# A change to a kernel

A Trainium2 kernel in raw Bass. Each change is traced through the code before it is run; then its result is given, and at the end why.

## The inputs

From the reference program:

~~~python
kernel_name = 'mk_audio_tower_d1_tok_audfeat512_r4_9cf363'
~~~

The reference program's inputs, by name, type and shape:

~~~text
x: float32 [64, 750, 2]
L0_tok_W: float32 [256, 128]
L0_tok_b: float32 [128]
L0_tok_gamma: float32 [128]
L0_tok_beta: float32 [128]
L0_attn_in_proj_w: float32 [384, 128]
L0_attn_in_proj_b: float32 [384]
L0_attn_out_proj_w: float32 [128, 128]
L0_attn_out_proj_b: float32 [128]
L0_attn_t: float32 [8]
L0_ffn_router_w: float32 [16, 128]
L0_ffn_gate_w: float32 [16, 128, 256]
L0_ffn_up_w: float32 [16, 128, 256]
L0_ffn_down_w: float32 [16, 256, 128]
~~~

## The kernel

This version passes the check below. Parts that the changes do not touch are left out, as marked.

~~~python
from contextlib import ExitStack
import numpy as np
import concourse.bass as bass
from concourse import mybir
F32 = mybir.dt.float32
U32 = mybir.dt.uint32
I32 = mybir.dt.int32
ALU = mybir.AluOpType
ACT = mybir.ActivationFunctionType
AX_X = mybir.AxisListType.X
P = 128
B = 64
S = 10
T = S // 2
D = 128
H = 8
DH = D // H
E = 16
F = 256
TOPK = 2
TOK = B * S
CHUNKS = S + 1
WROW = 2 * F + F
MAXB = TOK // P
NOV = (TOK * TOPK - E) // P
BLK = E + 1
ROWS = E * TOK
ROW = D + 2
NBUF = 4
FILL = 10
EPS_TOK = 1e-3
EPS_LN = 1e-5
FAR = -1e30
C_ID = 0
C_TRI = C_ID + P
C_ONE = C_TRI + P
C_HEAD = C_ONE + P
C_IOTA = C_HEAD + (2 * S - 1) * H
C_EBASE = C_IOTA + E
C_PAR = C_EBASE + E
C_DIST = C_PAR + P
C_HALF = C_DIST + T * S
C_THR = C_HALF + T
C_BLK = C_THR + MAXB - 1
C_DST = C_BLK + NOV
C_WQKV = C_DST + TOPK * T
C_WOUT = C_WQKV + 3 * D
C_WROUTE = C_WOUT + D
C_BQKV = C_WROUTE + E
C_END = C_BQKV + 3
# ... lines 51 to 68 left out
def audio_tower(nc, first, rows_d, gb, t_head, table, expert_w, out):
    with ExitStack() as ctx:
        def sb(name, shape, dt=F32):
            return ctx.enter_context(nc.sbuf_tensor(name, shape, dt))
        def sem(name):
            return ctx.enter_context(nc.semaphore(name))
        ps = ctx.enter_context(nc.psum_tensor("ps", [P, 8, 512], F32))
# ... lines 76 to 85 left out
        stats = sb("stats", [P, T, 6])
        mv = sb("mv", [P, T, 2])
        mve = sb("mve", [P, T])
        rstd = sb("rstd", [P, T])
        nmr = sb("nmr", [P, T])
# ... lines 91 to 99 left out
        bias = sb("bias", [2, T, S * H])
        prod = sb("prod", [P, T, S * P])
        sT = sb("sT", [S * H, T, P])
        mx = sb("mx", [P, 2, H])
        sc = sb("sc", [P, 2, S * H])
# ... lines 105 to 112 left out
        h2 = sb("h2", [P, T, D])
        pay = sb("pay", [P, TOPK, T, ROW])
# ... lines 115 to 124 left out
        slotf = sb("slotf", [P, T, TOPK])
        slot = sb("slot", [P, T, TOPK], U32)
        ovm = sb("ovm", [1, E, MAXB - 1])
        nov = sb("nov", [1, E])
# ... lines 129 to 137 left out
        blank = sb("blank", [P, FILL, ROW])
        xs = sb("xs", [P, NBUF, ROW])
        meta = sb("meta", [P, BLK + NOV, 2])
        xsT = sb("xsT", [P, NBUF, P])
        sg = sb("sg", [P, NBUF, F])
        hid = sb("hid", [P, 2, F])
        hidT = sb("hidT", [P, 2, 2, P])
        ys = sb("ys", [P, NBUF, D])
        yi = sb("yi", [P, NBUF], U32)
        yb = sb("yb", [P, T, TOPK, D])
        acc = sb("acc", [P, T, D])
        fin = sb("fin", [P, T, D])
        disp = nc.dram_tensor("disp", [ROWS, ROW], F32).ap()
        ybuf = nc.dram_tensor("ybuf", [TOPK * TOK, D], F32).ap()
        in_first = sem("in_first")
        in_rows = sem("in_rows")
        in_ln = sem("in_ln")
        in_head = sem("in_head")
        in_table = sem("in_table")
# ... lines 157 to 159 left out
        ones_set = sem("ones_set")
# ... lines 161 to 176 left out
        v_ready = sem("v_ready")
# ... lines 178 to 182 left out
        scores_ps = sem("scores_ps")
        sub_ready = sem("sub_ready")
        exp_ready = sem("exp_ready")
        pn_ready = sem("pn_ready")
        pv_ready = sem("pv_ready")
# ... lines 188 to 190 left out
        a_ps = sem("a_ps")
        pl = sem("pl")
        stats_ready = sem("stats_ready")
        nmr_ready = sem("nmr_ready")
        x2_ready = sem("x2_ready")
        h2_ready = sem("h2_ready")
# ... lines 197 to 222 left out
        over_done = sem("over_done")
        yb_in = [sem(f"yb_in{n}") for n in range(2)]
        fin_ready = sem("fin_ready")
        s_out = sem("s_out")
        ident = cst[:, C_ID:C_ID + P]
        outW = cst[:, C_WOUT:C_WOUT + D]
        routeW = cst[:, C_WROUTE:C_WROUTE + E]
        SCORES = (0, 4, 5, 6, 7)
        HEADS, ROUTE = 1, 2
        VALUES = 5
        IDLE = 7
        DISPATCHED = (0, 0, 1, 2, 5, 8, TOPK * T)
        EARLY = 2
        GATE, ROWS_T, HID_T, RESULT = (0, 1, 3, 4), 5, 6, (7, 2)
        FIRST_ROWS = (5, 6, 7)
        HALVES = ((0, 3), (3, T))
        def products(engine, i, a=0, b=S):
            return engine.tensor_tensor(
                prod[:, i, a * P:b * P].rearrange("p (k r b) -> p k r b", k=b - a, r=2),
                qT[:, i * P:(i + 1) * P].rearrange("p (r b) -> p r b", r=2).unsqueeze(1)
                .broadcast_to([P, b - a, 2, B]),
                kT[:, a * B:b * B].rearrange("p (k b) -> p k b", k=b - a).unsqueeze(2)
                .broadcast_to([P, b - a, 2, B]), ALU.mult)
        def weighted_values(engine, i):
            return engine.tensor_tensor(
                prodv[:, i % 2, :].rearrange("p (n d) -> p n d", d=DH),
                v[:, :].rearrange("p (n d) -> p n d", d=DH),
                pn[:, i % 2, :].unsqueeze(2).broadcast_to([P, S * H, DH]), ALU.mult)
        def twice(t):
            return (xnT[:, 2 * t:2 * t + 2, :, :],
                    ps[:, t, P:2 * P].rearrange("p (r b) -> p r b", r=2).unsqueeze(2).broadcast_to([P, 2, 2, B]))
        def stream_ps(t):
            return ps[:, SCORES[t], 3 * P:3 * P + D]
        block = ctx.enter_context(nc.Block())
        @block.sync
        def _(sp):
            sp.dma_start(xw[:, :], first).then_inc(in_first, 16)
            sp.dma_start(headT[:, :], t_head.partition_broadcast(2)).then_inc(in_head, 16)
            sp.wait_ge(s_blank, 2)
            sp.wait_ge(in_table, 16)
            sp.dma_start(disp.rearrange("(p n r) c -> p n (r c)", p=P, r=FILL),
                         blank[:, :, :].rearrange("p r c -> p (r c)").unsqueeze(1)
                         .broadcast_to([P, ROWS // P // FILL, FILL * ROW])).then_inc(s_filled, 16)
            for g in range(0, E, NBUF):
                sp.dma_start(expW[:, g * WROW:(g + NBUF) * WROW],
                             expert_w[:, g * WROW:(g + NBUF) * WROW]).then_inc(in_expert, 16)
            sp.wait_ge(s_disp, 16 * T * TOPK)
            for u in range(NBUF):
                sp.dma_start(xs[:, u, :], disp[u * TOK:u * TOK + P, :]).then_inc(xs_in[u], 16)
            with sp.Fori(1, E // NBUF) as g:
                for u in range(NBUF):
                    row = sp.snap((g * NBUF + u) * TOK)
                    sp.wait_ge(xs_used, g * NBUF + (u - NBUF + 1))
                    sp.dma_start(xs[:, u, :], disp[bass.ds(row, P), :]).then_inc(xs_in[u], 16)
            sp.wait_ge(ctl_ready, 1)
            n_over = sp.value_load(ctl[0:1, 0:1], min_val=0, max_val=NOV)
            row = sp.value_load(ctl[0:1, 1 + NOV:2 + NOV], min_val=0, max_val=ROWS // P - 1) * P
            sp.wait_ge(xs_used, E - NBUF + 1)
            sp.dma_start(xs[:, 0, :], disp[bass.ds(row, P), :]).then_inc(xs_in[0], 16)
            with sp.If(n_over > 1):
                with sp.Fori(1, NOV) as i:
                    with sp.If(i < n_over):
                        row = sp.snap(sp.value_load(ctl[0:1, bass.ds(i + (1 + NOV), 1)],
                                                    min_val=0, max_val=ROWS // P - 1) * P)
                        sp.wait_ge(y_ready, i + E)
                        sp.dma_start(xs[:, 0, :], disp[bass.ds(row, P), :]).then_inc(xs_over, 16)
                        sp.wait_ge(y_over, i * 16)
                        sp.sem_inc(over_done, 1)
            for u in range(NBUF):
                sp.wait_ge(y_out[u], 16 * (E // NBUF + (u == 0)))
            yv = ybuf.rearrange("(t j p) c -> p t j c", j=TOPK, p=P)
            for n, (a, b) in enumerate(HALVES):
                sp.dma_start(yb[:, a:b, :, :], yv[:, a:b, :, :]).then_inc(yb_in[n], 16)
            ov = out.rearrange("b (t r) d -> r b t d", r=2)
            for n, (a, b) in enumerate(HALVES):
                sp.wait_ge(fin_ready, n + 1)
                sp.dma_start(ov[0][:, a:b, :], fin[0:B, a:b, :]).then_inc(s_out, 16)
            sp.wait_ge(s_out, 16 * 4)
        @block.gpsimd
        def _(pool):
            nc.gpsimd.memset(blank[:, :, :], 0.0).then_inc(s_blank, 1)
            pool.wait_ge(s_blank, 1)
            nc.gpsimd.memset(blank[:, :, D:D + 1], float(4 * TOPK * TOK)).then_inc(s_blank, 1)
            pool.wait_ge(in_table, 16)
            def power(n, a, b):
                pool.wait_ge(var_ready, n)
                nc.gpsimd.tensor_tensor(rstd[:, a:b], mve[:, a:b], cst[:, C_HALF + a:C_HALF + b],
                                        ALU.pow).then_inc(rstd_ready, 1)
            for n in range(4):
                power(1 + n, *HALVES[n % 2])
            pool.wait_ge(in_ln, 16)
            pool.wait_ge(h_ready, 2)
            nc.gpsimd.tensor_tensor(hb[:, :, :], h[:, :, :], gbo[:, 2, :].unsqueeze(1).broadcast_to([P, T, D]),
                                    ALU.add).then_inc(hb_ready, 1)
            pool.wait_ge(k_ready, 1)
            pool.wait_ge(q_ready, 1)
            for i in range(EARLY, T):
                products(nc.gpsimd, i).then_inc(prod_ready, 1)
            def weigh(i):
                pool.wait_ge(v_ready, 1)
                pool.wait_ge(pn_ready, i + 1)
                weighted_values(nc.gpsimd, i).then_inc(pv_ready, 1)
            weigh(1)
            def dispatch(t, j):
                if t == 0 and j == 0:
                    pool.wait_ge(s_filled, 16)
                pool.wait_ge(slot_ready, t + 1)
                pool.wait_ge(x2_ready, TOPK * t + j + 1)
                nc.gpsimd.indirect_dma_start(
                    out=disp, out_offset=bass.IndirectOffsetOnAxis(ap=slot[:, t, j:j + 1], axis=0),
                    in_=pay[:, j, t, :], in_offset=None).then_inc(s_disp, 16)
            def scale_and_shift(t):
                pool.wait_ge(stats_ready, t + 1)
                nc.gpsimd.tensor_scalar(mve[:, t:t + 1], mv[:, t, 1:2], EPS_LN, None, ALU.add).then_inc(pl, 1)
                pool.wait_ge(pl, 3 * t + 1)
                nc.gpsimd.tensor_tensor(rstd[:, t:t + 1], mve[:, t:t + 1], cst[:, C_HALF + t:C_HALF + t + 1],
                                        ALU.pow).then_inc(pl, 1)
                pool.wait_ge(pl, 3 * t + 2)
                nc.gpsimd.tensor_scalar(nmr[:, t:t + 1], mv[:, t, 0:1], rstd[:, t:t + 1], -1.0,
                                        ALU.mult, ALU.mult).then_inc(pl, 1)
                pool.wait_ge(pl, 3 * t + 3)
                pool.sem_inc(nmr_ready, 1)
            for j in range(1, T + 2):
                if j <= T:
                    scale_and_shift(j - 1)
                if j + 1 < T:
                    weigh(j + 1)
                for n in range(DISPATCHED[j - 1], DISPATCHED[j]):
                    dispatch(n // TOPK, n % TOPK)
            def scatter(u, done):
                nc.gpsimd.indirect_dma_start(
                    out=ybuf, out_offset=bass.IndirectOffsetOnAxis(ap=yi[:, u:u + 1], axis=0),
                    in_=ys[:, u, :], in_offset=None, bounds_check=TOPK * TOK - 1,
                    oob_is_err=False).then_inc(done, 16)
            with pool.Fori(0, E // NBUF) as g:
                for u in range(NBUF):
                    pool.wait_ge(y_ready, g * NBUF + (u + 1))
                    pool.sem_inc(y_taken, 1)
                    scatter(u, y_out[u])
# ... lines 362 to 371 left out
        def _(act):
            act.wait_ge(tokB_clear, 1)
            act.dma_start(tokB[0:1, :], rows_d).then_inc(in_rows, 16)
            act.dma_start(gbo[:, :, :].rearrange("p a d -> p (a d)"), gb.partition_broadcast(P)).then_inc(in_ln, 16)
            act.dma_start(cst[:, :], table).then_inc(in_table, 16)
            act.wait_ge(ones_set, 1)
            nc.scalar.activation(actw[:, :], ones[0:1, 0:1], ACT.Exp)
            act.wait_ge(in_table, 16)
            for t in range(0, T, 2):
                act.wait_ge(xnT_ps, t + 1)
                nc.scalar.copy(*twice(t)).then_inc(xnT_even, 1)
            act.wait_ge(qk_ps, 1)
            nc.scalar.activation(kT[:, :], ps[:, 0:2, :].rearrange("p a b -> p (a b)")[:, 0:TOK],
                                 ACT.Identity, bias=cst[:, C_BQKV + 1:C_BQKV + 2]).then_inc(k_ready, 1)
            act.wait_ge(v_ps, 1)
            nc.scalar.copy(v[:, :], ps[:, VALUES:VALUES + 3, :].rearrange("p a b -> p (a b)")[:, 0:S * D]
                           ).then_inc(v_ready, 1)
            def exponent(i):
                act.wait_ge(sub_ready, i + 1)
                nc.scalar.activation(ex[:, i % 2, :], sc[:, i % 2, :], ACT.Exp).then_inc(exp_ready, 1)
            def take_scores(i):
                act.wait_ge(sT_ps, i + 1)
                nc.scalar.copy(sT[:, i, :], ps[0:S * H, SCORES[i], P:2 * P]).then_inc(sT_ready, 1)
            take_scores(0)
            exponent(0)
            take_scores(1)
            for j in range(T + 1):
                t = j - 1
                if j + 1 < T:
                    exponent(j + 1)
                if j + 2 < T:
                    take_scores(j + 2)
                if j >= 1:
                    act.wait_ge(nmr_ready, t + 1)
                    for n in range(TOPK):
                        nc.scalar.activation(pay[:, n, t, 0:D], stream_ps(t), ACT.Identity,
                                             bias=nmr[:, t:t + 1], scale=rstd[:, t:t + 1]).then_inc(x2_ready, 1)
                    nc.scalar.copy(h2[:, t, :], stream_ps(t)).then_inc(h2_ready, 1)
                    act.wait_ge(x2T_ps, t + 1)
                    nc.scalar.copy(x2T[:, t, :], ps[:, ROUTE, 0:P]).then_inc(x2T_ready, 1)
                if j < T:
                    act.wait_ge(o_ps, j + 1)
                    nc.scalar.activation(oT[:, j, :], ps[:, HEADS, 0:P], ACT.Identity,
                                         bias=cst[:, C_BQKV + 2:C_BQKV + 3]).then_inc(oT_ready, 1)
                if j >= 1:
                    act.wait_ge(top_ready, t + 1)
                    nc.scalar.activation(ed[:, t:t + 1], top[:, t, 0:1], ACT.Exp, bias=top[:, t, 1:2],
                                         scale=-1.0).then_inc(ed_ready, 1)
            nc.scalar.activation(actw[:, :], ones[0:1, 0:1], ACT.Silu)
            def take_rows(b, src, e, bank=ROWS_T):
                act.wait_ge(xsT_ps, e + 1)
                nc.scalar.copy(xsT[:, b, :], ps[:, bank, 0:P]).then_inc(xsT_ready, 1)
                nc.scalar.copy(meta[:, bass.ds(e, 1), :].rearrange("p a c -> p (a c)"),
                               xs[:, src, D:ROW]).then_inc(xs_used, 1)
            def silu(b, e):
                act.wait_ge(g_ps, e + 1)
                nc.scalar.activation(sg[:, b, :], ps[:, GATE[b], 0:F], ACT.Silu).then_inc(sg_ready, 1)
            AHEAD = 3
            for e in range(AHEAD):
                take_rows(e, e, e, FIRST_ROWS[e])
            with act.Fori(0, E // NBUF - 1) as g:
                for u in range(NBUF):
                    silu(u, g * NBUF + u)
                    take_rows((u + AHEAD) % NBUF, (u + AHEAD) % NBUF, g * NBUF + (u + AHEAD))
            for e in range(E - NBUF, BLK):
                silu(e % NBUF, e)
                if e + AHEAD < BLK:
                    take_rows((e + AHEAD) % NBUF, (e + AHEAD) % NBUF, e + AHEAD)
            n_over = act.value_load(ctl[0:1, 0:1], min_val=0, max_val=NOV)
            with act.If(n_over > 1):
                with act.Fori(1, NOV) as i:
                    with act.If(i < n_over):
                        take_rows(0, 0, i + E)
                        silu(0, i + E)
            ov = out.rearrange("b (t r) d -> r b t d", r=2)
            for n, (a, b) in enumerate(HALVES):
                act.wait_ge(fin_ready, n + 1)
                act.dma_start(ov[1][:, a:b, :], fin[B:P, a:b, :]).then_inc(s_out, 16)
        @block.vector
        def _(dve):
            count = [0]
            def mark(ins):
                count[0] += 1
                ins.then_inc(dv, 1)
                return count[0]
            def need(step):
                dve.wait_ge(dv, step)
# ... lines 459 to 464 left out
            def centre(n, a, b):
                for t in range(a, b):
                    dve.wait_ge(proj_ps, t + 1)
                    got = mark(nc.vector.bn_stats(stats[:, t, :], ps[:, t, 0:D]))
                    if t > a:
                        need(aggregated)
# ... lines 471 to 474 left out
                need(aggregated)
                nc.vector.tensor_scalar(mve[:, a:b], mv[:, a:b, 1], EPS_TOK, None, ALU.add).then_inc(var_ready, 1)
                return mark(nc.vector.scalar_tensor_tensor(pg[:, b - 1, :], ps[:, b - 1, 0:D], mv[:, b - 1, 0:1],
                                                           gbo[:, 0, :], ALU.subtract, ALU.mult))
            def scale(n, a, b, centred):
                dve.wait_ge(rstd_ready, n)
                need(centred)
# ... lines 482 to 491 left out
                need(got)
                nc.vector.tensor_scalar(mve[:, a:b], mv[:, a:b, 1], EPS_LN, None, ALU.add).then_inc(var_ready, 1)
            def normal(n, a, b):
                dve.wait_ge(rstd_ready, n)
                for t in range(a, b):
                    nc.vector.tensor_scalar(xn[:, t, :], h[:, t, :], mv[:, t, 0:1], rstd[:, t:t + 1],
                                            ALU.subtract, ALU.mult).then_inc(xn_ready, 1)
            (a0, b0), (a1, b1) = HALVES
            c0 = centre(1, a0, b0)
# ... lines 501 to 510 left out
            need(mark(nc.vector.scalar_tensor_tensor(sig[:, 1, :], sig[:, 0, :], 2.0, sig[:, 0, :],
                                                     ALU.mult, ALU.mult)))
            need(mark(nc.vector.tensor_scalar(sig[:, 2, :], sig[:, 1, :], 1e-37, None, ALU.max)))
            need(mark(nc.vector.reciprocal(sig[:, 3, :], sig[:, 2, :])))
            dve.wait_ge(in_table, 16)
            need(mark(nc.vector.tensor_tensor(
                bias[:, :, :].rearrange("r t (k h) -> r (t k) h", h=H),
                cst[0:2, C_DIST:C_DIST + T * S].unsqueeze(2).broadcast_to([2, T * S, H]),
                sig[:, 3, :].unsqueeze(1).broadcast_to([2, T * S, H]), ALU.mult)))
            nc.vector.tensor_scalar(bias[:, :, :], bias[:, :, :], FAR, None, ALU.max).then_inc(bias_ready, 1)
            nc.vector.tensor_copy(pay[:, :, :, D], cst[:, C_DST:C_WQKV].rearrange("p (j t) -> p j t", j=TOPK))
            dve.wait_ge(qk_ps, 2)
            nc.vector.tensor_scalar(qT[:, :], ps[:, 2:4, :].rearrange("p a b -> p (a b)")[:, 0:TOK],
                                    cst[:, C_BQKV:C_BQKV + 1], None, ALU.add).then_inc(q_ready, 1)
            dve.wait_ge(k_ready, 1)
            dve.wait_ge(q_ready, 1)
            for i in range(EARLY):
                for a in range(0, S, S // 2):
                    products(nc.vector, i, a, a + S // 2).then_inc(prod_first, 1)
            def minus_max_and_stats(i, t):
                score, add = i < T, 0 <= t < T
                if score:
                    b = i % 2
                    dve.wait_ge(scores_ps, i + 1)
                    s = ps[:, SCORES[i], 0:S * H].rearrange("p (k h) -> p k h", h=H)
                    most = mark(nc.vector.tensor_reduce(mx[:, b, :], s.rearrange("p k h -> p h k"), AX_X, ALU.max))
                    need(most)
                    nc.vector.tensor_tensor(
                        sc[:, b, :].rearrange("p (k h) -> p k h", h=H), s,
                        mx[:, b, :].unsqueeze(1).broadcast_to([P, S, H]), ALU.subtract).then_inc(sub_ready, 1)
                if add:
                    dve.wait_ge(a_ps, t + 1)
                    need(mark(nc.vector.bn_stats(stats[:, t, :], stream_ps(t))))
                    nc.vector.bn_aggr(mv[:, t, :], stats[:, t, :]).then_inc(stats_ready, 1)
            def softmax_and_slots(i, t):
                soft, place = i < T, t >= 0
                if place:
                    dve.wait_ge(ed_ready, t + 1)
                    one = mark(nc.vector.tensor_scalar(ed1[:, t:t + 1], ed[:, t:t + 1], 1.0, None, ALU.add))
                if soft:
                    b = i % 2
                    dve.wait_ge(exp_ready, i + 1)
                    total = mark(nc.vector.tensor_reduce(den[:, b, :], ex[:, b, :].rearrange("p (k h) -> p h k", h=H),
                                                         AX_X, ALU.add))
                if place:
                    need(one)
                    best = mark(nc.vector.reciprocal(pay[:, 0, t, D + 1:ROW], ed1[:, t:t + 1]))
                    dve.wait_ge(rank_ps, t + 1)
                    picked = mark(nc.vector.tensor_tensor(
                        spick[:, t, :, :], oh[:, t, :, :],
                        ps[:, SCORES[t], 2 * P:2 * P + E].unsqueeze(1).broadcast_to([P, TOPK, E]), ALU.mult))
                if soft:
                    need(total)
                    inverse = mark(nc.vector.reciprocal(rden[:, b, :], den[:, b, :]))
                if place:
                    need(best)
                    mark(nc.vector.tensor_tensor(pay[:, 1, t, D + 1:ROW], ed[:, t:t + 1], pay[:, 0, t, D + 1:ROW],
                                                 ALU.mult))
                    need(picked)
                    row = mark(nc.vector.tensor_reduce(slotf[:, t, :], spick[:, t, :, :], AX_X, ALU.add))
                if soft:
                    need(inverse)
                    nc.vector.tensor_tensor(
                        pn[:, b, :].rearrange("p (k h) -> p k h", h=H),
                        ex[:, b, :].rearrange("p (k h) -> p k h", h=H),
                        rden[:, b, :].unsqueeze(1).broadcast_to([P, S, H]), ALU.mult).then_inc(pn_ready, 1)
                if place:
                    mark(nc.vector.tensor_tensor(cum[:, t + 1, :], cum[:, t, :], mask[:, t, :], ALU.add))
                    need(row)
                    nc.vector.tensor_copy(slot[:, t, :], slotf[:, t, :]).then_inc(slot_ready, 1)
            def sum_keys(i):
                nc.vector.tensor_reduce(osum[:, i % 2, :], prodv[:, i % 2, :].rearrange("p (k c) -> p c k", k=S),
                                        AX_X, ALU.add).then_inc(osum_ready, 1)
            def route(i):
                dve.wait_ge(lg_ps, i + 1)
                lg = ps[:, ROUTE, P:P + E]
                nc.vector.max(top[:, i, :], lg).then_inc(top_ready, 1)
                dve.wait_ge(top_ready, i + 1)
                need(mark(nc.vector.max_index(topi[:, i, :], top[:, i, :], lg)))
                need(mark(nc.vector.tensor_copy(idxf[:, i, :], topi[:, i, 0:TOPK])))
                need(mark(nc.vector.tensor_tensor(
                    oh[:, i, :, :], cst[:, C_IOTA:C_IOTA + E].unsqueeze(1).broadcast_to([P, TOPK, E]),
                    idxf[:, i, :].unsqueeze(2).broadcast_to([P, TOPK, E]), ALU.is_equal)))
                nc.vector.tensor_tensor(mask[:, i, :], oh[:, i, 0, :], oh[:, i, 1, :], ALU.add).then_inc(mask_ready, 1)
            minus_max_and_stats(0, -1)
            softmax_and_slots(0, -1)
            for j in range(T + 2):
                minus_max_and_stats(j + 1, j - 1)
                if j == 0:
                    dve.wait_ge(v_ready, 1)
                    dve.wait_ge(pn_ready, 1)
                    weighted = mark(weighted_values(nc.vector, 0))
                softmax_and_slots(j + 1, j - 2)
                if j < T:
                    if j == 0:
                        need(weighted)
                    else:
                        dve.wait_ge(pv_ready, j)
                    sum_keys(j)
                if 1 <= j <= T:
                    route(j - 1)
            dve.wait_ge(cnt_ps, 1)
            cnt = ps[0:1, ROUTE, P + 2 * E:P + 3 * E]
            need(mark(nc.vector.tensor_tensor(ovm[:, :, :], cnt.unsqueeze(2).broadcast_to([1, E, MAXB - 1]),
                                              cst[0:1, C_THR:C_BLK].unsqueeze(1).broadcast_to([1, E, MAXB - 1]),
                                              ALU.is_gt)))
            need(mark(nc.vector.tensor_reduce(nov[:, :], ovm[:, :, :], AX_X, ALU.add)))
            need(mark(nc.vector.tensor_tensor_scan(novi[:, :], cst[0:1, C_ONE:C_ONE + E], nov[:, :], 0.0,
                                                   ALU.mult, ALU.add)))
            mark(nc.vector.tensor_copy(ctl[0:1, 0:1], novi[0:1, E - 1:E]))
            need(mark(nc.vector.tensor_tensor(
                eom[:, :, :], novi[0:1, :].unsqueeze(1).broadcast_to([1, NOV, E]),
                cst[0:1, C_BLK:C_BLK + NOV].unsqueeze(2).broadcast_to([1, NOV, E]), ALU.is_le)))
            mark(nc.vector.tensor_tensor(eov[:, :, :], eom[:, :, :], nov[0:1, :].unsqueeze(1)
                                         .broadcast_to([1, NOV, E]), ALU.mult))
            need(mark(nc.vector.tensor_reduce(eof[:, :], eom[:, :, :], AX_X, ALU.add)))
            mark(nc.vector.tensor_reduce(eob[:, :], eov[:, :, :], AX_X, ALU.add))
            need(mark(nc.vector.tensor_scalar(eof2[:, :], eof[:, :], float(E - 1), None, ALU.min)))
            mark(nc.vector.tensor_copy(ctl[0:1, 1:1 + NOV], eof2[:, :]))
            need(mark(nc.vector.scalar_tensor_tensor(eor[:, :], eof2[:, :], float(MAXB), cst[0:1, C_BLK:C_BLK + NOV],
                                                     ALU.mult, ALU.add)))
            need(mark(nc.vector.tensor_tensor(eor2[:, :], eor[:, :], eob[:, :], ALU.subtract)))
            need(mark(nc.vector.tensor_scalar(eor[:, :], eor2[:, :], 1.0, float(ROWS // P - 1), ALU.add, ALU.min)))
            need(mark(nc.vector.tensor_copy(ctl[0:1, 1 + NOV:], eor[:, :])))
            nc.vector.sem_inc(ctl_ready, 1)
            def gated(b, e):
                dve.wait_ge(sg_ready, e + 1)
                nc.vector.tensor_tensor(hid[:, b % 2, :], sg[:, b, :], ps[:, GATE[b], F:2 * F],
                                        ALU.mult).then_inc(hid_ready, 1)
            def take_hidden(b, e):
                dve.wait_ge(hidT_ps, e + 1)
                nc.vector.tensor_copy(hidT[:, b, :, :].rearrange("p c s -> p (c s)"),
                                      ps[:, HID_T, 0:F]).then_inc(hidT_ready, 1)
            def result(b, u, e):
                dve.wait_ge(y_ps, e + 1)
                nc.vector.tensor_copy(yi[:, u:u + 1], meta[:, bass.ds(e, 1), 0:1].rearrange("p a c -> p (a c)"))
                nc.vector.tensor_scalar(ys[:, u, :], ps[:, RESULT[b], 0:D],
                                        meta[:, bass.ds(e, 1), 1:2].rearrange("p a c -> p (a c)"), None,
                                        ALU.mult).then_inc(y_ready, 1)
# ... lines 650 to 655 left out
            def later(k, e):
                if not (isinstance(e, int) and e + 1 >= BLK):
                    gated((k + 2) % NBUF, e + 1)
                take_hidden((k + 1) % 2, e)
                dve.wait_ge(y_out[k], (e - (k + 1)) * (16 // NBUF))
                result(k % 2, k, e - 1)
# ... lines 662 to 668 left out
            n_over = dve.value_load(ctl[0:1, 0:1], min_val=0, max_val=NOV)
            dve.wait_ge(y_out[1], 16 * (E // NBUF))
            with dve.If(n_over > 1):
                with dve.Fori(1, NOV) as i:
                    with dve.If(i < n_over):
                        gated(0, i + E)
                        take_hidden(0, i + E)
                        result(0, 1, i + E)
            dve.wait_ge(h2_ready, T)
            for n, (a, b) in enumerate(HALVES):
                dve.wait_ge(yb_in[n], 16)
                need(mark(nc.vector.tensor_tensor(acc[:, a:b, :], h2[:, a:b, :], yb[:, a:b, 0, :], ALU.add)))
                nc.vector.tensor_tensor(fin[:, a:b, :], acc[:, a:b, :], yb[:, a:b, 1, :], ALU.add).then_inc(fin_ready, 1)
        @block.tensor
        def _(pe):
            mm = nc.tensor.matmul
            def keep_clock(n):
                for _ in range(n):
                    mm(ps[:, IDLE, 0:P], zeros[:, :], zeros[:, :], start=True, stop=True)
            pe.wait_ge(zeros_set, 1)
            keep_clock(8)
            pe.wait_ge(in_rows, 16)
# ... lines 691 to 703 left out
            def values(k):
                return mm(ps[:, VALUES + k // 4, (k % 4) * D:(k % 4 + 1) * D],
                          xnT[:, k, :, :].rearrange("p r b -> p (r b)"),
                          cst[:, C_WQKV + 2 * D:C_WQKV + 3 * D], start=True, stop=True)
# ... lines 708 to 715 left out
            last.then_inc(v_ps, 1)
            def scores(i, first=0, end=S):
                o = ps[0:S * H, SCORES[i], P:2 * P]
                if first == 0:
                    if i == 0:
                        pe.wait_ge(bias_ready, 1)
                        pe.wait_ge(k_ready, 1)
                    if i == 2:
                        pe.wait_ge(v_ready, 1)
                    mm(o, bias[:, i, :], cst[0:2, C_PAR:C_PAR + P], start=True, stop=False)
                    if i >= EARLY:
                        pe.wait_ge(prod_ready, i + 1 - EARLY)
                for k in range(first, end):
                    if i < EARLY and k % (S // 2) == 0:
                        pe.wait_ge(prod_first, 2 * i + k // (S // 2) + 1)
                    w = C_HEAD + (S - 1 - k) * H
                    last = mm(o, cst[:, w:w + S * H], prod[:, i, k * P:(k + 1) * P], start=False, stop=(k == S - 1))
                if end == S:
                    last.then_inc(sT_ps, 1)
            def scores_T(i):
                pe.wait_ge(sT_ready, i + 1)
                nc.tensor.transpose(ps[:, SCORES[i], 0:S * H], sT[:, i, :],
                                    cst[0:S * H, C_ID:C_ID + S * H]).then_inc(scores_ps, 1)
            def heads_T(i):
                pe.wait_ge(osum_ready, i + 1)
                nc.tensor.transpose(ps[:, HEADS, 0:P], osum[:, i % 2, :], ident).then_inc(o_ps, 1)
            def stream(i):
                if i == 0:
                    pe.wait_ge(hb_ready, 1)
                pe.wait_ge(sub_ready, i + 1)
                mm(stream_ps(i), ident, hb[:, i, :], start=True, stop=False)
            def project(i):
                pe.wait_ge(oT_ready, i + 1)
                mm(stream_ps(i), oT[:, i, :], outW, start=False, stop=True).then_inc(a_ps, 1)
            def normal_T(i):
                pe.wait_ge(x2_ready, TOPK * i + 1)
                nc.tensor.transpose(ps[:, ROUTE, 0:P], pay[:, 0, i, 0:D], ident).then_inc(x2T_ps, 1)
            def logits(i):
                pe.wait_ge(x2T_ready, i + 1)
                mm(ps[:, ROUTE, P:P + E], x2T[:, i, :], routeW, start=True, stop=True).then_inc(lg_ps, 1)
            def first_rows(i):
                pe.wait_ge(h2_ready, i + 1)
                o = ps[:, SCORES[i], 2 * P:2 * P + E]
                mm(o, ones[0:1, :], cst[0:1, C_EBASE:C_EBASE + E], start=True, stop=False)
                if i >= 1:
                    pe.wait_ge(slot_ready, i)
                    mm(o, cst[:, C_ONE:C_ONE + P], cum[:, i, :], start=False, stop=False)
            def ranks(i):
                o = ps[:, SCORES[i], 2 * P:2 * P + E]
                pe.wait_ge(mask_ready, i + 1)
                mm(o, cst[:, C_TRI:C_TRI + P], mask[:, i, :], start=False, stop=True).then_inc(rank_ps, 1)
            scores(0)
            scores(1, 0, 4)
            scores_T(0)
            scores(1, 4, S)
            scores(2, 0, 4)
            scores_T(1)
            scores(2, 4, S)
            scores(3)
            for j in range(T + 1):
                if j < T:
                    stream(j)
                if j >= 1:
                    normal_T(j - 1)
                if j < T:
                    heads_T(j)
                if j + 2 < T:
                    scores_T(j + 2)
                if j >= 1:
                    logits(j - 1)
                if j < T:
                    project(j)
                if j >= 1:
                    first_rows(j - 1)
                    ranks(j - 1)
                if j == 0:
                    scores(4)
            pe.wait_ge(slot_ready, T)
            mm(ps[:, ROUTE, P + 2 * E:P + 3 * E], cst[:, C_ONE:C_ONE + P], cum[:, T, :],
               start=True, stop=True).then_inc(cnt_ps, 1)
            keep_clock(16)
            pe.wait_ge(in_expert, 16 * (E // NBUF))
            def rows_T(src, e, landed, count, bank=ROWS_T):
                pe.wait_ge(landed, count)
                nc.tensor.transpose(ps[:, bank, 0:P], xs[:, src, 0:D], ident).then_inc(xsT_ps, 1)
            def gate_up(b, e, w):
                pe.wait_ge(xsT_ready, e + 1)
                mm(ps[:, GATE[b], :], xsT[:, b, :], expW[:, bass.ds(w * WROW, 2 * F)],
                   start=True, stop=True).then_inc(g_ps, 1)
            def hidden_T(b, e):
                pe.wait_ge(hid_ready, e + 2)
                for c in range(2):
                    last = nc.tensor.transpose(ps[:, HID_T, c * P:(c + 1) * P],
                                               hid[:, b, c * P:(c + 1) * P], ident)
                last.then_inc(hidT_ps, 1)
            def down(b, e, w):
                pe.wait_ge(hidT_ready, e + 1)
                for c in range(2):
                    last = mm(ps[:, RESULT[b], 0:D], hidT[:, b, c, :],
                              expW[:, bass.ds(w * WROW + (2 * F + c * D), D)], start=(c == 0), stop=(c == 1))
                last.then_inc(y_ps, 1)
# ... lines 817 to 855 left out
_ARGS = ["first", "rows", "gb", "t_head", "table", "expert_w"]
def kernel(x, L0_tok_W, L0_tok_b, L0_tok_gamma, L0_tok_beta, L0_attn_in_proj_w, L0_attn_in_proj_b,
# ... lines 858 to 882 left out
    for name in _ARGS:
        v = a(data[name])
        arrays[name + "_dram"] = v
        args.append(nc.dram_tensor(name + "_dram", v.shape, _mybir.dt.from_np(v.dtype), kind="ExternalInput").ap())
    out = nc.dram_tensor("out_dram", (B, S, D), _mybir.dt.float32, kind="ExternalOutput").ap()
# ... lines 888 to 891 left out
~~~

## The check

Each version is built for the chip and then run in the instruction-level simulator with its race detector on. The run must end, and the outputs must be finite and agree with the reference within bounds. A version can fail by a data race, a semaphore race, a deadlock, NaN or inf, wrong values, a read of memory that it has not written, or a refusal by the build. The simulator fills memory that was never written with NaN and refuses most reads of bytes that still belong to an earlier tile. The race detector takes semaphore waits and drains, with what follows from them, as order. Queue order serves between TensorE's matmuls and transposes, except in the row-tile case below; on another engine it does not order a compute instruction's write after an earlier compute instruction's read, whatever the distance. It also counts as data races, when nothing orders them, two engines on one PSUM bank and 32-partition quadrant, reads included; two matmuls from different row tiles of one tiling mode into one bank and quadrant; and two Pool instructions in which different Q7 cores both read or both write the same 16 partitions, the cores being counted from each operand's start partition. A wait on an engine's compute instruction covers its earlier compute instructions. Most reads of SBUF or PSUM bytes last written under another tensor's name are refused, padding included.

## Change 1, to the kernel above

~~~diff
--- before.py
+++ after.py
@@ -144,7 +144,7 @@
         hidT = sb("hidT", [P, 2, 2, P])
         ys = sb("ys", [P, NBUF, D])
         yi = sb("yi", [P, NBUF], U32)
-        yb = sb("yb", [P, T, TOPK, D])
+        yb = sb("yb", [P, TOPK, T, D])
         acc = sb("acc", [P, T, D])
         fin = sb("fin", [P, T, D])
         disp = nc.dram_tensor("disp", [ROWS, ROW], F32).ap()
@@ -231,7 +231,7 @@
         HEADS, ROUTE = 1, 2
         VALUES = 5
         IDLE = 7
-        DISPATCHED = (0, 0, 1, 2, 5, 8, TOPK * T)
+        SENT = (0, 0, 1, 4, 8, TOPK * T)
         EARLY = 2
         GATE, ROWS_T, HID_T, RESULT = (0, 1, 3, 4), 5, 6, (7, 2)
         FIRST_ROWS = (5, 6, 7)
@@ -290,14 +290,12 @@
                         sp.sem_inc(over_done, 1)
             for u in range(NBUF):
                 sp.wait_ge(y_out[u], 16 * (E // NBUF + (u == 0)))
-            yv = ybuf.rearrange("(t j p) c -> p t j c", j=TOPK, p=P)
-            for n, (a, b) in enumerate(HALVES):
-                sp.dma_start(yb[:, a:b, :, :], yv[:, a:b, :, :]).then_inc(yb_in[n], 16)
-            ov = out.rearrange("b (t r) d -> r b t d", r=2)
-            for n, (a, b) in enumerate(HALVES):
-                sp.wait_ge(fin_ready, n + 1)
-                sp.dma_start(ov[0][:, a:b, :], fin[0:B, a:b, :]).then_inc(s_out, 16)
-            sp.wait_ge(s_out, 16 * 4)
+            yv = ybuf.rearrange("(t j p) c -> j p t c", j=TOPK, p=P)
+            for n in range(TOPK):
+                sp.dma_start(yb[:, n, :, :], yv[n]).then_inc(yb_in[n], 16)
+            sp.wait_ge(fin_ready, 1)
+            sp.dma_start(out.rearrange("b (t r) d -> r b t d", r=2)[0], fin[0:B, :, :]).then_inc(s_out, 16)
+            sp.wait_ge(s_out, 16 * 2)
         @block.gpsimd
         def _(pool):
             nc.gpsimd.memset(blank[:, :, :], 0.0).then_inc(s_blank, 1)
@@ -322,7 +320,6 @@
                 pool.wait_ge(v_ready, 1)
                 pool.wait_ge(pn_ready, i + 1)
                 weighted_values(nc.gpsimd, i).then_inc(pv_ready, 1)
-            weigh(1)
             def dispatch(t, j):
                 if t == 0 and j == 0:
                     pool.wait_ge(s_filled, 16)
@@ -342,13 +339,15 @@
                                         ALU.mult, ALU.mult).then_inc(pl, 1)
                 pool.wait_ge(pl, 3 * t + 3)
                 pool.sem_inc(nmr_ready, 1)
-            for j in range(1, T + 2):
-                if j <= T:
-                    scale_and_shift(j - 1)
-                if j + 1 < T:
-                    weigh(j + 1)
-                for n in range(DISPATCHED[j - 1], DISPATCHED[j]):
+            sent = 0
+            for j in range(T + 1):
+                if j < T:
+                    scale_and_shift(j)
+                if EARLY <= j + 2 < T:
+                    weigh(j + 2)
+                for n in range(sent, SENT[j]):
                     dispatch(n // TOPK, n % TOPK)
+                sent = SENT[j]
             def scatter(u, done):
                 nc.gpsimd.indirect_dma_start(
                     out=ybuf, out_offset=bass.IndirectOffsetOnAxis(ap=yi[:, u:u + 1], axis=0),
@@ -392,27 +391,32 @@
             def take_scores(i):
                 act.wait_ge(sT_ps, i + 1)
                 nc.scalar.copy(sT[:, i, :], ps[0:S * H, SCORES[i], P:2 * P]).then_inc(sT_ready, 1)
-            take_scores(0)
-            exponent(0)
-            take_scores(1)
+            def normalised(t, n):
+                act.wait_ge(nmr_ready, t + 1)
+                nc.scalar.activation(pay[:, n, t, 0:D], stream_ps(t), ACT.Identity,
+                                     bias=nmr[:, t:t + 1], scale=rstd[:, t:t + 1]).then_inc(x2_ready, 1)
+            for i in range(2):
+                take_scores(i)
+                exponent(i)
+            take_scores(2)
             for j in range(T + 1):
                 t = j - 1
-                if j + 1 < T:
-                    exponent(j + 1)
-                if j + 2 < T:
-                    take_scores(j + 2)
                 if j >= 1:
-                    act.wait_ge(nmr_ready, t + 1)
-                    for n in range(TOPK):
-                        nc.scalar.activation(pay[:, n, t, 0:D], stream_ps(t), ACT.Identity,
-                                             bias=nmr[:, t:t + 1], scale=rstd[:, t:t + 1]).then_inc(x2_ready, 1)
+                    normalised(t, 0)
                     nc.scalar.copy(h2[:, t, :], stream_ps(t)).then_inc(h2_ready, 1)
                     act.wait_ge(x2T_ps, t + 1)
                     nc.scalar.copy(x2T[:, t, :], ps[:, ROUTE, 0:P]).then_inc(x2T_ready, 1)
+                    normalised(t, 1)
+                if 1 <= j and j + 2 < T:
+                    exponent(j + 2)
                 if j < T:
                     act.wait_ge(o_ps, j + 1)
                     nc.scalar.activation(oT[:, j, :], ps[:, HEADS, 0:P], ACT.Identity,
                                          bias=cst[:, C_BQKV + 2:C_BQKV + 3]).then_inc(oT_ready, 1)
+                if j == 0:
+                    exponent(2)
+                if j + 3 < T:
+                    take_scores(j + 3)
                 if j >= 1:
                     act.wait_ge(top_ready, t + 1)
                     nc.scalar.activation(ed[:, t:t + 1], top[:, t, 0:1], ACT.Exp, bias=top[:, t, 1:2],
@@ -443,10 +447,8 @@
                     with act.If(i < n_over):
                         take_rows(0, 0, i + E)
                         silu(0, i + E)
-            ov = out.rearrange("b (t r) d -> r b t d", r=2)
-            for n, (a, b) in enumerate(HALVES):
-                act.wait_ge(fin_ready, n + 1)
-                act.dma_start(ov[1][:, a:b, :], fin[B:P, a:b, :]).then_inc(s_out, 16)
+            act.wait_ge(fin_ready, 1)
+            act.dma_start(out.rearrange("b (t r) d -> r b t d", r=2)[1], fin[B:P, :, :]).then_inc(s_out, 16)
         @block.vector
         def _(dve):
             count = [0]
@@ -527,21 +529,18 @@
             for i in range(EARLY):
                 for a in range(0, S, S // 2):
                     products(nc.vector, i, a, a + S // 2).then_inc(prod_first, 1)
-            def minus_max_and_stats(i, t):
-                score, add = i < T, 0 <= t < T
-                if score:
-                    b = i % 2
-                    dve.wait_ge(scores_ps, i + 1)
-                    s = ps[:, SCORES[i], 0:S * H].rearrange("p (k h) -> p k h", h=H)
-                    most = mark(nc.vector.tensor_reduce(mx[:, b, :], s.rearrange("p k h -> p h k"), AX_X, ALU.max))
-                    need(most)
-                    nc.vector.tensor_tensor(
-                        sc[:, b, :].rearrange("p (k h) -> p k h", h=H), s,
-                        mx[:, b, :].unsqueeze(1).broadcast_to([P, S, H]), ALU.subtract).then_inc(sub_ready, 1)
-                if add:
-                    dve.wait_ge(a_ps, t + 1)
-                    need(mark(nc.vector.bn_stats(stats[:, t, :], stream_ps(t))))
-                    nc.vector.bn_aggr(mv[:, t, :], stats[:, t, :]).then_inc(stats_ready, 1)
+            def minus_max(i):
+                b = i % 2
+                dve.wait_ge(scores_ps, i + 1)
+                s = ps[:, SCORES[i], 0:S * H].rearrange("p (k h) -> p k h", h=H)
+                need(mark(nc.vector.tensor_reduce(mx[:, b, :], s.rearrange("p k h -> p h k"), AX_X, ALU.max)))
+                nc.vector.tensor_tensor(
+                    sc[:, b, :].rearrange("p (k h) -> p k h", h=H), s,
+                    mx[:, b, :].unsqueeze(1).broadcast_to([P, S, H]), ALU.subtract).then_inc(sub_ready, 1)
+            def stream_stats(t):
+                dve.wait_ge(a_ps, t + 1)
+                need(mark(nc.vector.bn_stats(stats[:, t, :], stream_ps(t))))
+                nc.vector.bn_aggr(mv[:, t, :], stats[:, t, :]).then_inc(stats_ready, 1)
             def softmax_and_slots(i, t):
                 soft, place = i < T, t >= 0
                 if place:
@@ -578,6 +577,10 @@
                     mark(nc.vector.tensor_tensor(cum[:, t + 1, :], cum[:, t, :], mask[:, t, :], ALU.add))
                     need(row)
                     nc.vector.tensor_copy(slot[:, t, :], slotf[:, t, :]).then_inc(slot_ready, 1)
+            def weigh(i):
+                dve.wait_ge(v_ready, 1)
+                dve.wait_ge(pn_ready, i + 1)
+                return mark(weighted_values(nc.vector, i))
             def sum_keys(i):
                 nc.vector.tensor_reduce(osum[:, i % 2, :], prodv[:, i % 2, :].rearrange("p (k c) -> p c k", k=S),
                                         AX_X, ALU.add).then_inc(osum_ready, 1)
@@ -592,23 +595,31 @@
                     oh[:, i, :, :], cst[:, C_IOTA:C_IOTA + E].unsqueeze(1).broadcast_to([P, TOPK, E]),
                     idxf[:, i, :].unsqueeze(2).broadcast_to([P, TOPK, E]), ALU.is_equal)))
                 nc.vector.tensor_tensor(mask[:, i, :], oh[:, i, 0, :], oh[:, i, 1, :], ALU.add).then_inc(mask_ready, 1)
-            minus_max_and_stats(0, -1)
+            minus_max(0)
             softmax_and_slots(0, -1)
+            weighted = weigh(0)
+            minus_max(1)
             for j in range(T + 2):
-                minus_max_and_stats(j + 1, j - 1)
-                if j == 0:
-                    dve.wait_ge(v_ready, 1)
-                    dve.wait_ge(pn_ready, 1)
-                    weighted = mark(weighted_values(nc.vector, 0))
-                softmax_and_slots(j + 1, j - 2)
                 if j < T:
-                    if j == 0:
+                    if j < EARLY:
                         need(weighted)
                     else:
-                        dve.wait_ge(pv_ready, j)
+                        dve.wait_ge(pv_ready, j + 1 - EARLY)
                     sum_keys(j)
+                if j == 0:
+                    softmax_and_slots(1, -1)
+                    minus_max(2)
+                else:
+                    softmax_and_slots(j + 2, j - 2)
+                if j < T:
+                    stream_stats(j)
+                if j == 0:
+                    softmax_and_slots(2, -1)
+                    weighted = weigh(1)
                 if 1 <= j <= T:
                     route(j - 1)
+                if j + 3 < T:
+                    minus_max(j + 3)
             dve.wait_ge(cnt_ps, 1)
             cnt = ps[0:1, ROUTE, P + 2 * E:P + 3 * E]
             need(mark(nc.vector.tensor_tensor(ovm[:, :, :], cnt.unsqueeze(2).broadcast_to([1, E, MAXB - 1]),
@@ -675,10 +686,10 @@
                         take_hidden(0, i + E)
                         result(0, 1, i + E)
             dve.wait_ge(h2_ready, T)
-            for n, (a, b) in enumerate(HALVES):
-                dve.wait_ge(yb_in[n], 16)
-                need(mark(nc.vector.tensor_tensor(acc[:, a:b, :], h2[:, a:b, :], yb[:, a:b, 0, :], ALU.add)))
-                nc.vector.tensor_tensor(fin[:, a:b, :], acc[:, a:b, :], yb[:, a:b, 1, :], ALU.add).then_inc(fin_ready, 1)
+            dve.wait_ge(yb_in[0], 16)
+            need(mark(nc.vector.tensor_tensor(acc[:, :, :], h2[:, :, :], yb[:, 0, :, :], ALU.add)))
+            dve.wait_ge(yb_in[1], 16)
+            nc.vector.tensor_tensor(fin[:, :, :], acc[:, :, :], yb[:, 1, :, :], ALU.add).then_inc(fin_ready, 1)
         @block.tensor
         def _(pe):
             mm = nc.tensor.matmul
@@ -754,7 +765,7 @@
                 pe.wait_ge(x2T_ready, i + 1)
                 mm(ps[:, ROUTE, P:P + E], x2T[:, i, :], routeW, start=True, stop=True).then_inc(lg_ps, 1)
             def first_rows(i):
-                pe.wait_ge(h2_ready, i + 1)
+                pe.wait_ge(x2_ready, TOPK * (i + 1))
                 o = ps[:, SCORES[i], 2 * P:2 * P + E]
                 mm(o, ones[0:1, :], cst[0:1, C_EBASE:C_EBASE + E], start=True, stop=False)
                 if i >= 1:
@@ -771,25 +782,35 @@
             scores(2, 0, 4)
             scores_T(1)
             scores(2, 4, S)
-            scores(3)
+            scores(3, 0, 4)
+            scores_T(2)
             for j in range(T + 1):
                 if j < T:
                     stream(j)
                 if j >= 1:
                     normal_T(j - 1)
-                if j < T:
-                    heads_T(j)
-                if j + 2 < T:
-                    scores_T(j + 2)
+                if j == 1:
+                    scores(4, 5, 7)
                 if j >= 1:
                     logits(j - 1)
                 if j < T:
+                    heads_T(j)
+                if j == 0:
+                    scores(3, 4, 6)
+                if j == 1:
+                    scores(4, 7, 8)
+                if j < T:
                     project(j)
+                if j == 0:
+                    scores(3, 6, S)
+                    scores(4, 0, 5)
+                    scores_T(3)
+                if j == 1:
+                    scores(4, 8, S)
+                    scores_T(4)
                 if j >= 1:
                     first_rows(j - 1)
                     ranks(j - 1)
-                if j == 0:
-                    scores(4)
             pe.wait_ge(slot_ready, T)
             mm(ps[:, ROUTE, P + 2 * E:P + 3 * E], cst[:, C_ONE:C_ONE + P], cum[:, T, :],
                start=True, stop=True).then_inc(cnt_ps, 1)
~~~

### Trace

1. Hunks in order.
 - `yb` becomes `[P, TOPK, T, D]`, same size.
 - `DISPATCHED` becomes `SENT` (6 entries).
 - SP: two `yb` loads split by choice, one output DMA, wait 32.
 - Pool: `weigh(1)` removed; loop j=0..5 with `scale_and_shift(j)`, `weigh(j+2)`, dispatches.
 - ACT: `normalised` split, `exponent`/`take_scores` moved, one output DMA.
 - DVE: `minus_max`, `stream_stats`, own `weigh` for 0 and 1, new loop order, whole-tile tail.
 - PE: `first_rows` waits `x2_ready` instead of `h2_ready`; `scores(3)` and `scores(4)` split and interleaved; `scores_T(2..4)` and `heads_T` moved.

2. Coverage of indices. DVE: `minus_max` runs 0, 1, then 2 and 3 (j=0), 4 (j=1). Softmax runs 0, 1 and 2 (j=0), 3 (j=1), 4 (j=2). Place uses t=j-2, so 0..4 for j=2..6. Statistics run 0..4 at j=0..4, routes 0..4 at j=1..5. ACT: exponents 0, 1, 2 (j=0), 3 (j=1), 4 (j=2); scores 0, 1, 2, then 3 and 4. Pool weighs 2, 3, 4; `SENT` gives dispatches 0, then 1-3, 4-7, 8-9. Each index occurs once.

3. Deadlock in the prologue? PE reaches `scores_T(1)` needing `sT_ready` 2, given by ACT's second take. ACT's `exponent(1)` needs `sub_ready` 2, from `minus_max(1)`, which needs `scores_ps` 2: already possible. ACT then takes 2, and PE's `scores_T(2)` proceeds. `scores(2)` needs `prod_ready` 1 from Pool, whose products precede everything that waits on the softmax.

4. Iteration 0. DVE `sum_keys(0)` frees `heads_T(0)`; ACT copies `oT` 0 and `project(0)` runs. DVE softmax 1 has `exp_ready` 2, `minus_max(2)` gives `sub_ready` 3, ACT `exponent(2)` runs after `oT` 0. `stream_stats(0)` has `a_ps` 1. Softmax 2 follows `exp_ready` 3. `minus_max(3)` needs `scores_T(3)`, which needs ACT's `take_scores(3)`, after `scores(3, 6, S)`. No cycle.

5. Iteration 1. ACT's `normalised(0, 0)` needs `nmr_ready` 1; Pool does it before `weigh(2)`. `normal_T(0)` gives `x2T_ps` 1. `exponent(3)` has `sub_ready` 4 from DVE's j=0 tail. `heads_T(1)` needs `sum_keys(1)`, which waits only on DVE's `weighted`. `take_scores(4)` follows `project(1)` and `scores(4, 8, S)`. `route(0)` then gives `mask_ready` 1 and `top_ready` 1. PE's `scores_T(4)` precedes `first_rows(0)`; ACT's `take_scores(4)` precedes its wait on `top_ready`, so `minus_max(4)` is served.

6. Middle trip j=2. `sum_keys(2)` waits `pv_ready` 1, Pool's `weigh(2)`, whose `pn_ready` 3 came at DVE j=0. Softmax(4, 0) needs `exp_ready` 5 (ACT j=2, before `oT` 2), `ed_ready` 1 (end of ACT j=1) and `rank_ps` 1 (end of PE j=1). Pool `weigh(4)` and dispatch 0 need `pn_ready` 5 and `slot_ready` 1, both from that call. `first_rows(1)` needs `slot_ready` 1, from the same call, before `stream_stats(2)`.
 Last trips: `sum_keys(4)` waits `pv_ready` 3, `weigh(4)`. `first_rows(4)` needs `slot_ready` 4, placed at DVE j=5 before `route(4)`. Pool's dispatches to t=3 come after `scale_and_shift(4)`. All end.

7. Does early `stream_stats(t)`, now before `route(t-1)`, let `normal_T(t)` overwrite bank 2 while DVE reads logits? `x2_ready` no longer implies the route. PE, however, passed `pe.wait_ge(mask_ready, i + 1)` in `ranks(t-1)` at iteration t, before `normal_T(t)` at t+1. That wait covers max and max_index.

8. ACT reads stream bank `SCORES[t]` three times. `first_rows(t)` writes there. The last read is now `normalised(t, 1)`, the second `x2_ready` of the tile; `x2_ready >= 2(t+1)` covers it and the earlier h2 copy. Keeping `h2_ready` would not have. `normal_T` at 2t+1 is the slot 0 payload, the right one. ACT's reads follow DVE's bn_stats through `stats_ready` and `nmr_ready`.

9. Accumulation bits. The Trainium skill's PSUM page says that a first matmul clears the bits of the whole bank in its quadrants. The partial group 3 is in bank 6: between its parts PE writes banks 5 (`scores_T(2)`), 0 and 1. Group 4 in bank 7 is split by writes to banks 6, 4, 2 and 1. `scores_T(3)` and `scores_T(4)` follow their complete groups. Between `stream(0)` and `project(0)` come banks 1 and 6; between `stream(1)` and `project(1)` banks 2, 7, 1; none clears bank 0 or 4.
 Banks 5-7 held the values; PE waits `v_ready` in `scores(2)`, before groups 3 and 4. `stream(j)` waits `sub_ready` j+1, so DVE is done with the scores.

10. Double buffers on parity.
 - `sc`/`mx`: `minus_max(2)` follows `exp_ready` 2, `minus_max(3)` also needs only 2, `minus_max(4)` follows `exp_ready` 3. Subtracts are ordered through ACT.
 - `ex`: `exponent(2)` on `sub_ready` 3 is after softmax 0; `exponent(3)` on 4 after softmax 1; `exponent(4)` on 5 after softmax 2.
 - `pn`: softmax 2 follows `need(weighted)` of 0; softmax 3 that of 1; softmax 4 follows `pv_ready` 1.
 - `rden`: pn multiply 0 is waited by DVE `weigh(0)`, 1 by `weigh(1)`; multiply 2 is covered by `need(total)` in softmax 3.
 - `prodv`: Pool `weigh(2)` on `pn_ready` 3 is after `sum_keys(0)`; `weigh(3)` on 4 after `sum_keys(1)`; `weigh(4)` on 5 after `sum_keys(2)`.
 - `osum`: `sum_keys(2)` follows `a_ps` 1 and `sum_keys(3)` follows `a_ps` 2, with `heads_T` before `project` on PE.

11. Removing Pool's `weigh(1)` removes waits on `v_ready` and `pn_ready` 2 before `scale_and_shift(0)`. Its writes to `mve` and `rstd` need the earlier readers done: `stats_ready` 1 comes after DVE's `rstd_ready` 4 wait and its normal step. That closes it. `weigh(2)` carries `v_ready` itself.

12. DVE dependencies: `cum` reads `mask`; `rank_ps` t+1 follows PE's `mask_ready` t+1. The previous `cum` is covered by later `need`. `bn_stats` to `bn_aggr` keeps its `need`. Dispatch still waits `slot_ready` and `x2_ready`, covering all payload columns.

13. Tail. ybuf row (t·2+j)·128+p goes to `yb[p, j, t]`, shapes `[128, 5, 128]` on both sides. The first add waits `yb_in[0]`, the second `need` and `yb_in[1]`. `fin_ready` reaches 1 once; both DMAs wait 1; `s_out` totals 32, awaited in full. `[0]` and `[1]` give 64×5×128, matching `fin`.

14. Constants and some setup lines are left out; nothing printed depends on a changed name there. The riskiest new access is the transpose into bank 2 after the statistics moved ahead of the route, closed by `pe.wait_ge(mask_ready, i + 1)` in `ranks`. No fault was found; a pass is the forecast.

Verdict before the run: it passes the check (chance of passing: 90 in 100).

### Result

The version passed the check.

## Why change 1 passed

A near version failed with a data race:

~~~text
PsumBankConflict: PSUM bank conflict (core 0): PE WRITE(ps) and the earlier Activation READ(ps) both use PSUM bank 7, partitions 0-31, and nothing orders them: the earlier instruction is Activation instruction #48 and engine PE is only synchronized with Activation instructions through #47.
Prior Instruction I-483 : ACT Activation wait:S[nmr_ready]>=5 out=[dt.float32@pay_set+1170:[[1300, 128], [1, 128]]] in=[dt.float32@ps_set+3968:[[4096, 128], [1, 128]], dt.float32@nmr_set+4:[[5, 128], [1, 1]], dt.float32@rstd_set+4:[[5, 128], [1, 1]], 0] func=ActivationFunctionType.Identity  update:S[x2_ready]++1
[cut]
~~~

From that version to this one:

~~~diff
--- before.py
+++ after.py
@@ -766,5 +766,5 @@
                 mm(ps[:, ROUTE, P:P + E], x2T[:, i, :], routeW, start=True, stop=True).then_inc(lg_ps, 1)
             def first_rows(i):
-                pe.wait_ge(h2_ready, i + 1)
+                pe.wait_ge(x2_ready, TOPK * (i + 1))
                 o = ps[:, SCORES[i], 2 * P:2 * P + E]
                 mm(o, ones[0:1, :], cst[0:1, C_EBASE:C_EBASE + E], start=True, stop=False)
~~~

The riskiest spot is PSUM bank `SCORES[t]`. ACT's second payload read, `normalised(t, 1)`, now comes after the `h2` copy, and PE then writes that bank in `first_rows(t)`. The new `pe.wait_ge(x2_ready, TOPK * (i + 1))` waits for that second read and, ACT being FIFO, covers the copy before it.

The near version differs only in keeping `pe.wait_ge(h2_ready, i + 1)`. Its message names the uncovered read: `pay_set+1170` = 1·650 + 4·130 is n=1, t=4; `ps_set+3968` = 7·512 + 384 is `stream_ps(4)`. PE was synchronized only through Activation #47, and this read is #48. The PE write is cut, so it is likely the first matmul of `first_rows(4)`.

Tiles 0 to 3 have a second guard: `project(j)` waits `oT_ready` j+1, whose ACT instruction follows `normalised(j-1, 1)`, before `first_rows(j-1)`. At j=5 there is no `project`, so tile 4 rests on the new wait alone. In the earlier kernel both activations preceded the copy, so `h2_ready` covered them.

The rule is stated by the check and the message. The Trainium skill's PSUM page makes two engines on one bank and quadrant a hardware error. This version on a chip: not run.

The trace in hindsight. Step 8 decided it: it found the moved third read and the `x2_ready` count of 2(t+1) that covers it. Step 8 left out that `oT_ready` already guards tiles 0 to 3, so the changed wait is decisive for tile 4 only, as the near run shows. Step 7 holds on recount: `mask_ready` is waited for before the next transpose into bank 2. Step 11 rests partly on left-out lines, since the `normal` calls are not printed. The pass settles, for the simulator, the deadlock walk of steps 3 to 6 and the parity buffers of step 10.

To carry over. When a reader of a PSUM bank is moved past the instruction whose semaphore releases that bank, check that the writer on another engine waits for the new last reader. Check the final trip separately, where a neighbouring wait such as the one in `project` drops out.
